# A change to a kernel

A Trainium2 kernel in raw Bass. Each change is traced through the code before it is run; then its result is given, and at the end why.

## The inputs

The reference program's inputs, by name, type and shape:

~~~text
x: float32 [128, 64, 256]
adj: float32 [64, 64]
L0_gnn_Wg0: float32 [256, 256]
L0_gnn_bg0: float32 [256]
L0_gnn_Wg1: float32 [256, 256]
L0_gnn_bg1: float32 [256]
L0_gnn_Wih: float32 [4, 1024, 256]
L0_gnn_Whh: float32 [4, 1024, 256]
L0_gnn_bih: float32 [4, 1024]
L0_gnn_bhh: float32 [4, 1024]
L1_gnn_W1: float32 [256, 512]
L1_gnn_W2: float32 [512, 1024]
L1_gnn_W3: float32 [1024, 256]
L2_gnn_W1: float32 [256, 128]
L2_gnn_b1: float32 [128]
L2_gnn_W2: float32 [128, 256]
L2_gnn_b2: float32 [256]
L3_gnn_W_lin: float32 [256, 256]
L3_gnn_W_val: float32 [256, 256]
L3_gnn_a: float32 [4, 64]
L3_gnn_W_out: float32 [256, 256]
L3_gnn_src: int32 [512]
L3_gnn_dst: int32 [512]
~~~

## The kernel

This version passes the check below. Parts that the changes do not touch are left out, as marked.

~~~python
from contextlib import ExitStack
import concourse.bass as bass
from concourse import mybir
ALU = mybir.AluOpType
ACT = mybir.ActivationFunctionType
F32 = mybir.dt.float32
BF16 = mybir.dt.bfloat16
F32R = mybir.dt.float32r
I32 = mybir.dt.int32
AX_X = mybir.AxisListType.X
BATCH, T, D = 128, 64, 256
P = 128
GB = 16
NGRP = BATCH // GB
GT = GB * T
TILES = GT // P
HALF = TILES // 2
HN = HALF * P
EDGES = 512
HEADS = 4
CH = EDGES // P
ROWS = GB * HEADS
NH = T // 2
LN_EPS = 1e-5
TINY = 1e-30
MAX_SKIP = 4
SECTIONS = 32
MID = T // 2
PASSES = 5
class Laplacian:
    def __init__(self, sb, sem):
        N = T
# ... lines 33 to 56 left out
STEPS_A_TURN = 8
def reflect(nc, dve, link, lap, row_ps, w_ps, k):
    N = T
    v = nc.vector
    M, V, Vr, Wr, OH, MK, sc, k1, junk = lap.M, lap.V, lap.Vr, lap.Wr, lap.OH, lap.MK, lap.sc, lap.k1, lap.junk
    link(v.tensor_scalar(OH[:, :], lap.iota[:, 0:N], k1[:, 0:1], None, ALU.is_equal), wait=False)
    link(v.tensor_scalar(MK[:, :], lap.iota[:, 0:N], k1[:, 0:1], None, ALU.is_gt))
    dve.wait_ge(lap.row_ok, k + 1)
    link(v.tensor_tensor(Vr[:, :], row_ps, MK[:, :], ALU.mult), wait=False)
    link(v.tensor_tensor_reduce(junk[:, 0, :], row_ps, OH[:, :], 1.0, 0.0, ALU.mult, ALU.add,
                                 sc[:, 11:12]))
# ... lines 68 to 78 left out
    link(v.scalar_tensor_tensor(sc[:, 16:17], sc[:, 15:16], sc[:, 15:16], sc[:, 12:13], ALU.mult,
                                 ALU.add))
    link(v.reciprocal(sc[:, 17:18], sc[:, 16:17]), wait=False)
    link(v.tensor_scalar(sc[:, 18:19], sc[:, 12:13], 2.0 * TINY, 2.0, ALU.is_gt, ALU.mult))
    link(v.tensor_tensor(sc[:, 19:20], sc[:, 17:18], sc[:, 18:19], ALU.mult), wait=False)
    link(v.tensor_tensor_reduce(junk[:, 2, :], M[:, :], V[:, :], 1.0, 0.0, ALU.mult, ALU.add,
                                 sc[:, 20:21]))
    link(v.tensor_tensor(sc[:, 21:22], sc[:, 20:21], sc[:, 19:20], ALU.mult))
    v.tensor_scalar(lap.DG[:, :], lap.ident[0:N, 0:N], sc[0:N, 21:22], None, ALU.mult).then_inc(lap.dg_ok, 1)
    link(v.tensor_tensor_reduce(junk[:, 3, :], V[:, :], lap.neg_id[:, :], 1.0, 0.0, ALU.mult, ALU.add,
                                 sc[:, 22:23]), wait=False)
    link(v.tensor_tensor(sc[:, 23:24], sc[:, 21:22], lap.is_q[:, :], ALU.mult))
    dve.wait_ge(lap.w_ok, k + 1)
# ... lines 92 to 95 left out
    link(v.tensor_tensor_reduce(junk[:, 5, :], Wr[:, :], lap.neg_id[:, :], 1.0, sc[:, 23:24], ALU.mult,
                                 ALU.add, sc[:, 26:27]), wait=False)
    link(v.scalar_tensor_tensor(M[:, :], Wr[:, :], sc[:, 22:23], M[:, :], ALU.mult, ALU.add))
    link(v.scalar_tensor_tensor(M[:, :], V[:, :], sc[:, 26:27], M[:, :], ALU.mult, ALU.add), wait=False)
    link(v.tensor_scalar(k1[:, :], k1[:, :], 1.0, None, ALU.add))
    v.tensor_scalar(lap.SEL[:, :], lap.pidx[0:N, :], k1[0:N, 0:1], -1.0, ALU.subtract, ALU.is_equal).then_inc(lap.sel_ok, 1)
def prepare(nc, dram, keep):
    N = T
    with ExitStack() as ctx:
        def sb(name, shape, dt=F32):
            return ctx.enter_context(nc.sbuf_tensor(name, shape, dt))
        def sem(name):
            return ctx.enter_context(nc.semaphore(name))
        ps = ctx.enter_context(nc.psum_tensor("ps_prep", [P, 8, 512], F32))
# ... lines 110 to 126 left out
        def _(sp):
            for half in range(2):
                rows = slice(half * N, half * N + N)
                sp.dma_start(adj[rows, :], dram["adj"]).then_inc(loaded, 16)
                sp.dma_start(adjT[rows, :], dram["adjT"]).then_inc(loaded, 16)
            keep["load_weights"](sp, "layer 0")
        @block.gpsimd
        def _(pool):
            nc.gpsimd.iota(pidx[:, :], pattern=[[0, P]], base=0, channel_multiplier=1).then_inc(made, 1)
            nc.gpsimd.iota(iota_i[:, :], pattern=[[1, P]], base=0, channel_multiplier=0).then_inc(made, 1)
            nc.gpsimd.memset(lap.half_pow[:, :], 0.5).then_inc(made, 1)
            nc.gpsimd.memset(lap.mhalf_pow[:, :], -0.5).then_inc(made, 1)
            nc.gpsimd.memset(ones[:, :], 1.0).then_inc(made, 1)
            pool.wait_ge(made, 5)
            pool.wait_ge(pw_in, 1)
            nc.gpsimd.tensor_tensor(sc[:, 1:2], sc[:, 0:1], lap.mhalf_pow[:, 0:1], ALU.pow).then_inc(pw_out, 1)
        @block.tensor
        def _(pe):
            pe.wait_ge(tr_in, 1)
            nc.tensor.matmul(ps[0:N, 7, 0:N], ones[:, 0:N], DG[:, :], start=True, stop=True)
            nc.tensor.matmul(ps[0:N, 7, N:2 * N], ones[:, 0:N], adjT[0:N, :], start=True, stop=True)\
                .then_inc(tr_out, 1)
        @block.vector
        def _(dve):
            done = [0]
            def link(ins):
                done[0] += 1
                ins.then_inc(link_s, 1)
                dve.wait_ge(link_s, done[0])
# ... lines 156 to 167 left out
            for half in range(2):
                r = slice(half * N, half * N + N)
                v.tensor_copy(bda[r, r], adjT[r, :])
                link(v.tensor_tensor(bdw[r, r], adjT[r, :], adjT[r, :], ALU.mult))
            link(v.tensor_reduce(sc[:, 5:6], adj[:, :], AX_X, ALU.add))
            link(v.tensor_reduce(sc[:, 6:7], adjT[:, :], AX_X, ALU.add))
            link(v.memset(OH[:, :], 0.0))
            for half in range(2):
# ... lines 176 to 202 left out
class EdgeData:
    def __init__(self, sb, sem):
        N = T
# ... lines 206 to 242 left out
def eigenvectors(nc, dram, keep):
    N = T
    with ExitStack() as ctx:
        def sb(name, shape, dt=F32):
            return ctx.enter_context(nc.sbuf_tensor(name, shape, dt))
        def sem(name):
            return ctx.enter_context(nc.semaphore(name))
# ... lines 250 to 253 left out
        ps = ctx.enter_context(nc.psum_tensor("ps_e", [P, 8, 512], F32))
        D_ = sb("Drow", [P, N])
        E_all = sb("Erow", [P, N])
        nE2_all = sb("nE2", [P, N])
        D_end = sb("D_end", [P, MID])
        nE2_end = sb("nE2_end", [P, MID])
        pair_sum = sb("pair_sum", [P, P])
        DL = sb("DL", [P, MID, SECTIONS])
        neg = sb("neg", [P, MID, SECTIONS])
        halves = sb("halves", [P, 2, SECTIONS])
        lam = sb("lam", [P, SECTIONS])
        steps = sb("steps", [P, SECTIONS])
# ... lines 266 to 268 left out
        PD = sb("PD", [N, N, 8])
        QP = sb("QP", [N, N, 8])
        nE2P = sb("nE2P", [N, N, 8])
        nEP = sb("nEP", [N, N, 2])
        RP = sb("RP", [N, N, 2])
        ZP = sb("ZP", [N, N, 2])
        gam = sb("gam", [N, N])
        dlt = sb("dlt", [N, N])
        Z = sb("Z", [N, N])
        BE = sb("BEc", [N, 32, 6])
        BC = sb("BCc", [N, 32, 6])
        BZ = sb("BZc", [N, 32, 6])
        BM = sb("BMc", [N, 32, 6])
# ... lines 282 to 285 left out
        ms = sem("ms_link")
# ... lines 287 to 289 left out
        E = keep["edges"]
# ... lines 291 to 333 left out
            def made(ins):
                done[0] += 1
                ins.then_inc(prep, 1)
                pool.wait_ge(prep, done[0])
# ... lines 338 to 361 left out
        def edge_products(pe):
            mm = nc.tensor.matmul
            pe.wait_ge(aa_in, 1)
            mm(ps[0:N, 0, :], adjT[:, :], DST[0:N, :], start=True, stop=True).then_inc(aa_ps, 1)
            pe.wait_ge(z_in, 1)
            mm(ps[:, 1, :], ones[:, :], ES[0:N, :], start=True, stop=True).then_inc(z_ps, 1)
        def edge_logarithms(act):
            a = nc.scalar.activation
            act.wait_ge(aa_ps, 1)
            a(ES[0:N, :], ps[0:N, 0, :], ACT.Copy).then_inc(aa_sb, 1)
            act.wait_ge(z_ps, 1)
            act.wait_ge(w_in, B_DMAS * 16)
            act.wait_ge(const, 5)
            a(LOGA[:, :], ps[:, 1, :], ACT.Ln, bias=eps[:, 0:1])
        block = ctx.enter_context(nc.Block())
        @block.sync
        def _(sp):
            load(sp)
        @block.scalar
        def _(act):
            edge_logarithms(act)
        @block.gpsimd
        def _(pool):
            constants(pool)
            pool.wait_ge(pw_in, 1)
            nc.gpsimd.tensor_tensor(st_lanes[0:N, 11:12], st_lanes[0:N, 10:11], lap.mhalf_pow[0:N, 0:1], ALU.pow).then_inc(pw_out, 1)
        @block.tensor
        def _(pe):
# ... lines 390 to 393 left out
            with pe.Fori(0, PASSES) as it:
                pe.wait_ge(halves_in, it + 1)
                nc.tensor.matmul(ps[:, 7, 0:2 * SECTIONS], pair_sum[:, :], halves[:, :, :], start=True, stop=True)\
                    .then_inc(halves_out, 1)
            edge_products(pe)
# ... lines 399 to 406 left out
        def _(dve):
            done = [0]
            st = st_lanes
            def link(ins, wait=True):
                done[0] += 1
                ins.then_inc(link_s, 1)
                if wait:
                    dve.wait_ge(link_s, done[0])
            v = nc.vector
            link(v.tensor_tensor(MK[0:N, :], iota[0:N, 0:N], pidx_f[0:N, 0:N], ALU.subtract))
            link(v.tensor_scalar(MK[0:N, :], MK[0:N, :], -1.0, None, ALU.is_equal))
            link(v.tensor_tensor(SEL[:, 0:N], M[0:N, :], MK[0:N, :], ALU.mult))
            v.tensor_tensor(DG[:, :], M[0:N, :], ident[0:N, 0:N], ALU.mult).then_inc(tr_in, 1)
            dve.wait_ge(tr_out, 1)
            link(v.tensor_copy(D_[:, :], ps[:, 2, 0:N]))
            link(v.tensor_copy(E_all[:, :], ps[:, 2, N:2 * N]))
            link(v.tensor_copy(QT2[:, 0:N], ps[0:N, 3, N:P]))
            link(v.tensor_copy(QT2[:, N:P], ps[0:N, 3, N:P]))
            for half in range(2):
                r = slice(half * N, half * N + N)
                link(v.tensor_copy(pair_sum[r, :].rearrange("p (b n) -> p b n", n=N),
                                   ident[r, r].rearrange("p (o n) -> p o n", o=1).to_broadcast([N, 2, N])))
            aE, G, t0 = Vr[:, :], V[:, :], Wr[:, :]
            link(v.scalar_tensor_tensor(aE, E_all[:, :], -1.0, E_all[:, :], ALU.mult, ALU.max))
            link(v.tensor_tensor(t0, E_all[:, :], E_all[:, :], ALU.mult))
            link(v.tensor_scalar(nE2_all[:, :], t0, TINY, -1.0, ALU.max, ALU.mult))
            link(v.tensor_copy(G, aE))
            link(v.tensor_tensor(G[:, 1:N], aE[:, 1:N], aE[:, 0:N - 1], ALU.add))
            link(v.tensor_tensor(t0, D_[:, :], G, ALU.subtract))
            link(v.tensor_reduce(st[:, 0:1], t0, AX_X, ALU.min))
            link(v.tensor_tensor(t0, D_[:, :], G, ALU.add))
            link(v.tensor_reduce(st[:, 1:2], t0, AX_X, ALU.max))
            link(v.tensor_tensor(st[:, 2:3], st[:, 1:2], st[:, 0:1], ALU.subtract))
            link(v.tensor_scalar(st[:, 3:4], st[:, 2:3], 1.002, 1e-6, ALU.mult, ALU.add))
            link(v.scalar_tensor_tensor(st[:, 0:1], st[:, 3:4], -1e-3, st[:, 0:1], ALU.mult, ALU.add))
            link(v.tensor_scalar(st[:, 4:5], st[:, 3:4], 1.0 / (SECTIONS + 1), None, ALU.mult))
            link(v.tensor_scalar(steps[:, :], iota[:, 0:SECTIONS], 1.0, None, ALU.add))
            v.tensor_copy(D_end[0:N, :], D_[0:N, 0:MID])
            v.tensor_copy(nE2_end[0:N, :], nE2_all[0:N, 0:MID])
            v.tensor_copy(D_end[N:P, :], D_[N:P, N - 1:MID - 1:-1])
            v.tensor_copy(nE2_end[N:P, :], nE2_all[N:P, N - 2:MID - 2:-1])
            lane = st[:, 8:9]
            link(v.tensor_scalar(lane, is_q[:, :], float(N), pidx_f[:, 0:1], ALU.mult, ALU.add))
            PER = 2 * (MID - 1) + 15
            with dve.Fori(0, PASSES) as it:
                base = dve.snap(it * PER)
                n = [0]
                def mlink(ins, wait=True):
                    n[0] += 1
                    ins.then_inc(ms, 1)
                    if wait:
                        dve.wait_ge(ms, base + n[0])
                mlink(v.tensor_scalar(lam[:, :], steps[:, :], st[:, 4:5], st[:, 0:1], ALU.mult, ALU.add))
                mlink(v.tensor_tensor(DL[:, :, :], col(D_end[:, :]).to_broadcast([P, MID, SECTIONS]),
                                      lam[:, :].rearrange("p (o f) -> p o f", o=1).to_broadcast([P, MID, SECTIONS]),
                                      ALU.subtract))
                for j in range(1, MID):
                    mlink(v.reciprocal(rc[:, :], DL[:, j - 1, :]))
                    mlink(v.scalar_tensor_tensor(DL[:, j, :], rc[:, :], nE2_end[:, j - 1:j], DL[:, j, :], ALU.mult,
                                                 ALU.add))
                mlink(v.tensor_copy(halves[0:N, 0, :], DL[0:N, MID - 1, :]), wait=False)
                mlink(v.reciprocal(halves[N:P, 0, :], DL[N:P, MID - 1, :]))
                mlink(v.tensor_scalar(halves[N:P, 0, :], halves[N:P, 0, :], nE2_end[N:P, MID - 1:MID], None, ALU.mult))
                mlink(v.tensor_scalar(halves[:, 0, :], halves[:, 0, :], 1e30, -1e30, ALU.min, ALU.max), wait=False)
                mlink(v.tensor_scalar(neg[:, :, :], DL[:, :, :], 0.0, None, ALU.is_lt))
                mlink(v.tensor_reduce(halves[0:N, 1, :], neg[0:N, 0:MID - 1, :].rearrange("p k f -> p f k"), AX_X,
                                      ALU.add), wait=False)
                mlink(v.tensor_reduce(halves[N:P, 1, :], neg[N:P, :, :].rearrange("p k f -> p f k"), AX_X, ALU.add))
                dve.sem_inc(halves_in, 1)
                dve.wait_ge(halves_out, it + 1)
                mlink(v.tensor_scalar(rc[:, :], ps[:, 7, 0:SECTIONS], 0.0, None, ALU.is_lt))
                mlink(v.tensor_tensor(cnt[:, :], rc[:, :], ps[:, 7, SECTIONS:2 * SECTIONS], ALU.add))
                mlink(v.tensor_scalar(lam[:, :], cnt[:, :], lane, None, ALU.is_le))
                mlink(v.tensor_reduce(st[:, 5:6], lam[:, :], AX_X, ALU.add))
                mlink(v.scalar_tensor_tensor(st[:, 0:1], st[:, 5:6], st[:, 4:5], st[:, 0:1], ALU.mult, ALU.add))
                mlink(v.tensor_scalar(st[:, 4:5], st[:, 4:5], 1.0 / (SECTIONS + 1), None, ALU.mult))
                assert n[0] == PER, n[0]
            lamc = st[:, 6:7]
            link(v.scalar_tensor_tensor(lamc, st[:, 4:5], 0.5 * (SECTIONS + 1), st[:, 0:1], ALU.mult, ALU.add))
            v.tensor_scalar(DG[:, :], ident[0:N, 0:N], lamc[0:N], None, ALU.mult).then_inc(tr_in, 1)
            K = N - 1
            aE, E_, nE2, st = aE[0:N], E_all[0:N], nE2_all[0:N], st_lanes[0:N]
            link(v.memset(PD[:, :, :], 1.0))
            link(v.memset(nE2P[:, :, :], 0.0))
            link(v.memset(nEP[:, :, :], 0.0))
            link(v.memset(BE[:, :, :], 0.0))
            link(v.tensor_scalar(PD[:, :, 0], D_[0:N, :], st[:, 6:7], None, ALU.subtract))
            v.tensor_copy(PD[:, :, 1], PD[:, ::-1, 0])
            v.tensor_copy(nE2P[:, 0:K, 0], nE2[:, 0:K])
            v.tensor_copy(nE2P[:, 0:K, 1], nE2[:, K - 1::-1])
            link(v.tensor_scalar(nEP[:, 0:K, 0], E_[:, 0:K], -1.0, None, ALU.mult))
            v.tensor_copy(nEP[:, 0:K, 1], nEP[:, K - 1::-1, 0])
            chains = [(15, -1, 16, 15), (16, 1, 16, 15), (31, -1, 32, 31), (32, 1, 32, 31), (47, -1, 16, 47),
                      (48, 1, 16, 47)]
            def part(c):
                start, way, size, seam = chains[c]
                last = start + way * (size - 1)
                if way > 0:
                    return slice(start, start + size), slice(start, start + size - 1), size, seam
                stop = last - 1 if last else None
                return slice(start, stop, -1), slice(start - 1, stop, -1), size, seam
            for c in range(6):
                rows, between, size, seam = part(c)
                v.tensor_copy(PD[:, 0:size, 2 + c], PD[:, rows, 0])
                link(v.tensor_copy(BE[:, 0:size - 1, c], E_[:, between]))
                link(v.tensor_tensor(PD[:, 0, 2 + c:3 + c], PD[:, 0, 2 + c:3 + c], aE[:, seam:seam + 1],
                                     ALU.subtract))
            link(v.tensor_tensor(nE2P[:, 0:MID, 2:8], BE[:, :, :], BE[:, :, :], ALU.mult))
            link(v.tensor_scalar(nE2P[:, 0:MID, 2:8], nE2P[:, 0:MID, 2:8], TINY, -1.0, ALU.max, ALU.mult))
            link(v.tensor_copy(QP[:, 0, :], PD[:, 0, :]))
            for k in range(1, N):
                w = 8 if k < MID else 2
                link(v.reciprocal(rc[0:N, 0:w], QP[:, k - 1, 0:w]))
                link(v.tensor_tensor(rc[0:N, 8:8 + w], rc[0:N, 0:w], nE2P[:, k - 1, 0:w], ALU.mult))
                link(v.tensor_tensor(QP[:, k, 0:w], rc[0:N, 8:8 + w], PD[:, k, 0:w], ALU.add))
            link(v.tensor_scalar(QP[:, :, 0:2], QP[:, :, 0:2], 1e30, -1e30, ALU.min, ALU.max))
            v.reciprocal(BM[:, :, :], QP[:, 0:MID, 2:8])
            link(v.reciprocal(RP[:, :, :], QP[:, :, 0:2]))
            v.tensor_scalar(BM[:, :, :], BM[:, :, :], 1e30, -1e30, ALU.min, ALU.max)
            link(v.tensor_scalar(RP[:, :, :], RP[:, :, :], 1e30, -1e30, ALU.min, ALU.max))
            v.tensor_tensor(BM[:, :, :], BM[:, :, :], BE[:, :, :], ALU.mult)
            link(v.tensor_tensor(RP[:, :, :], RP[:, :, :], nEP[:, :, :], ALU.mult))
            link(v.tensor_tensor(gam[:, :], QP[:, :, 0], QP[:, ::-1, 1], ALU.add))
            link(v.tensor_tensor(gam[:, :], gam[:, :], PD[:, :, 0], ALU.subtract))
            link(v.scalar_tensor_tensor(gam[:, :], gam[:, :], -1.0, gam[:, :], ALU.mult, ALU.max))
            link(v.tensor_reduce(st[:, 7:8], gam[:, :], AX_X, ALU.min))
            link(v.tensor_scalar(dlt[:, :], gam[:, :], st[:, 7:8], None, ALU.is_le))
            link(v.tensor_copy(ZP[:, :, 0], dlt[:, :]))
            link(v.tensor_copy(ZP[:, :, 1], dlt[:, ::-1]))
            link(v.memset(BC[:, 0, :], 1.0))
            for j in range(K - 1, -1, -1):
                link(v.tensor_tensor(rc[0:N, 0:2], RP[:, j, :], ZP[:, j + 1, :], ALU.mult))
                up = K - j
                if up < MID:
                    link(v.tensor_tensor(BC[:, up, :], BC[:, up - 1, :], BM[:, up - 1, :], ALU.mult), wait=False)
                link(v.tensor_tensor(ZP[:, j, :], rc[0:N, 0:2], ZP[:, j, :], ALU.add))
            link(v.tensor_tensor(Z[:, :], ZP[:, :, 0], ZP[:, ::-1, 1], ALU.add))
# ... lines 544 to 550 left out
            for c in range(6):
                rows, _, size, _ = part(c)
                link(v.tensor_copy(BZ[:, 0:size, c], gam[:, rows]), wait=False)
            link(v.tensor_scalar(BC[:, :, :], BC[:, :, :], 1e18, -1e18, ALU.min, ALU.max))
            link(v.tensor_tensor(BC[:, :, :], BC[:, :, :], BC[:, :, :], ALU.mult))
            link(v.tensor_reduce(st[:, 20:26], BZ[:, :, :].rearrange("p j c -> p c j"), AX_X, ALU.max))
            link(v.tensor_tensor(BM[:, :, :], BZ[:, :, :],
                                 st[:, 20:26].rearrange("p (o c) -> p o c", o=1).to_broadcast([N, 32, 6]),
                                 ALU.is_ge))
            link(v.tensor_tensor(BM[:, :, :], BM[:, :, :], BZ[:, :, :], ALU.mult))
            link(v.tensor_tensor(BM[:, :, :], BM[:, :, :], BC[:, :, :], ALU.mult))
            link(v.tensor_reduce(st[:, 26:32], BM[:, :, :].rearrange("p j c -> p c j"), AX_X, ALU.add))
            mx = st[:, 20:26].rearrange("p (b s) -> p b s", s=2)
            q2 = st[:, 26:32].rearrange("p (b s) -> p b s", s=2)
# ... lines 565 to 574 left out
            link(v.tensor_tensor(r_at, r2, Z[:, 15:48:16], ALU.add))
            link(v.tensor_reduce(st[:, 48:49], Z[:, 0:N:16], AX_X, ALU.add))
            link(v.tensor_scalar(st[:, 41:42], st[:, 48:49], -1.0, None, ALU.mult))
            dve.wait_ge(tr_out, 2)
            link(v.tensor_copy(dlt[:, :], ps[0:N, 4, 0:N]))
            link(v.tensor_tensor(dlt[:, :], dlt[:, :], dlt[:, :], ALU.mult))
            link(v.tensor_reduce(st[:, 49:50], dlt[:, :], AX_X, ALU.max))
            link(v.tensor_scalar(st[:, 50:51], st[:, 49:50], (8 * 2.0 ** -24) ** 2, None, ALU.mult))
            link(v.tensor_tensor(r2, r_at, r_at, ALU.mult))
# ... lines 584 to 593 left out
            def choose(out, flag, yes, no):
                link(v.tensor_tensor(st[:, 62:63], yes, no, ALU.subtract))
                link(v.scalar_tensor_tensor(out, st[:, 62:63], flag, no, ALU.mult, ALU.add))
# ... lines 597 to 612 left out
def col(ap):
    return ap.rearrange("p (n o) -> p n o", o=1)
def settle(eng, passed):
    eng.sem_inc(passed, 1)
FIRST = (0, 0)
def at(turn, per, n):
    j, k = turn
    return add(j * (2 * per), k * per + n)
def add(base, n):
    return base + n
def layer_norm(nc, eng, link, ln_value, rows, stats, mv, var, rstd, var_ready, rstd_ready, passed):
    row_statistics(nc, eng, link, rows, stats, mv, var, var_ready, passed)
    return scale_rows(nc, eng, ln_value, rows, mv, rstd, rstd_ready)
def row_statistics(nc, eng, link, rows, stats, mv, var, var_ready, passed):
    v = nc.vector
    for t in range(HALF):
        ins = v.bn_stats(stats[:, t, :], rows[:, t, :])
    link(ins)
    settle(eng, passed)
    for t in range(HALF):
        ins = v.bn_aggr(mv[:, t, :], stats[:, t, :])
    link(ins)
    v.tensor_scalar(var[:, :], mv[:, :, 1], LN_EPS, None, ALU.add).then_inc(var_ready, 1)
def scale_rows(nc, eng, ln_value, rows, mv, rstd, rstd_ready):
    v = nc.vector
    eng.wait_ge(rstd_ready, ln_value[0] + 1)
    for t in range(HALF):
        ins = v.tensor_scalar(rows[:, t, :], rows[:, t, :], mv[:, t, 0:1], rstd[:, t:t + 1], ALU.subtract, ALU.mult)
    return ins
def lstm_units():
    units = [(1, tile, 0, fc) for tile in range(2) for fc in range(2)]
    for p in range(2, MAX_SKIP + 1):
        units += [(p, 0, step, fc) for step in range(p) for fc in range(2)]
    return units
UNITS = lstm_units()
FIRST_UNIT = {p: min(u for u, x in enumerate(UNITS) if x[0] == p) for p in range(1, MAX_SKIP + 1)}
def gates_of(step):
    return (0, 2, 3) if step == 0 else (0, 2, 1, 3)
def f_count(u):
    return sum(1 for x in UNITS[:u] if x[2] > 0)
def windows(buf, kc, p, tile, step):
    if p == 1:
        return buf[:, kc, tile * 512:(tile + 1) * 512]
    nw = T // p
    return buf[:, kc, :].rearrange("q (b t) -> q b t", t=T)[:, :, step:step + (nw - 1) * p + 1:p]
def width(p):
    return 512 if p == 1 else GB * (T // p)
def cells(ap, p):
    w = ap[:, 0:width(p)]
    return w if p == 1 else w.rearrange("q (b w) -> q b w", b=GB)
def layers_0_1(nc, dram, keep):
    with ExitStack() as ctx:
        def sb(name, shape, dt=F32):
            return ctx.enter_context(nc.sbuf_tensor(name, shape, dt))
        def sem(name):
            return ctx.enter_context(nc.semaphore(name))
        w = keep["w"]
        ps = ctx.enter_context(nc.psum_tensor("ps_a", [P, 8, 512], F32))
        X = sb("a_x", [P, TILES, D])
        XR = sb("a_xr", [P, TILES, D])
        AXT = sb("a_axt", [P, 2, GT])
        Y = sb("a_y", [P, TILES, D])
        arena = sb("a_arena", [P, 16384])
        H1T = arena[:, 0:2048].rearrange("p (c n) -> p c n", c=2)
        HT = arena[:, 2048:4096].rearrange("p (c n) -> p c n", c=2)
        HB = arena[:, 4096:6144].rearrange("p (c n) -> p c n", c=2)
        GATE = arena[:, 6144:10240].rearrange("p (f g n) -> p f g n", f=2, g=4)
        C = arena[:, 10240:11264].rearrange("p (f n) -> p f n", f=2)
        HS = arena[:, 11264:13312].rearrange("p (s f n) -> p s f n", s=2, f=2)
        TMP = arena[:, 13312:13824]
        S1 = arena[:, 0:4096].rearrange("p (t n) -> p t n", t=TILES)
        WS = arena[:, 4096:8192].rearrange("p (h c n) -> p h c n", h=2, c=4)
# ... lines 685 to 692 left out
        HH = STEPS_A_TURN
        HH_EARLY = 2
        ROW_AT = [4, 9, 16, 21, 26, 31, 36, 41]
        W_AT = [7, 12, 19, 24, 29, 34, 39, 44]
# ... lines 697 to 723 left out
        NU = len(UNITS)
        NF = f_count(NU)
        LN_CALLS = 4
# ... lines 727 to 743 left out
        def _(pool):
            nc.gpsimd.memset(mhalf[:, :], -0.5).then_inc(const, 1)
            pool.wait_ge(const, 1)
            with pool.Fori(0, NGRP) as i:
                for n in range(LN_CALLS):
                    pool.wait_ge(var_ready, i * LN_CALLS + (n + 1))
                    nc.gpsimd.tensor_tensor(rstd[:, :], var[:, :], mhalf[:, :], ALU.pow).then_inc(rstd_ready, 1)
                    if n == 1:
                        for q in range(HH):
                            pool.wait_ge(lap.n2_ok, i * HH + (q + 1))
                            nc.gpsimd.tensor_tensor(lap.sc[:, 4:5], lap.sc[:, 3:4], lap.half_pow[:, :], ALU.pow)\
                                .then_inc(lap.nrm_ok, 1)
        @block.tensor
        def _(pe):
            mm = nc.tensor.matmul
            def reflect_row(i, q):
                pe.wait_ge(lap.sel_ok, i * HH + (q + 1))
                mm(row_ps[q], lap.SEL[:, :], lap.M[0:T, :], start=True, stop=True).then_inc(lap.row_ok, 1)
            def reflect_w(i, q):
                pe.wait_ge(lap.dg_ok, i * HH + (q + 1))
                mm(w_ps[q], lap.ones[:, :], lap.DG[:, :], start=True, stop=True).then_inc(lap.w_ok, 1)
            def reflection_slot(i, n):
                if n in ROW_AT:
                    reflect_row(i, ROW_AT.index(n))
                if n in W_AT:
                    reflect_w(i, W_AT.index(n))
            def mix_nodes(h, src, fcs, banks, mat, tok):
                for c in range(fcs):
                    for t in range(HALF):
                        last = mm(ps[:, banks + c, t * P:(t + 1) * P], src[:, tok + t, c * P:(c + 1) * P], mat[:, :],
                                  start=True, stop=True)
                return last
            keep["weights_wait"](pe, "layer 0")
            with pe.Fori(0, NGRP) as i:
# ... lines 778 to 781 left out
                for h in range(2):
                    pe.wait_ge(ax_sb, i * 2 + (h + 1))
                    for oc in range(2):
                        o = ps[:, 4 * h + 2 + oc, :]
                        mm(o, w["bg0"][0:1, oc * P:(oc + 1) * P], w["rowsum"][0:1, :], start=True, stop=False)
                        for kc in range(2):
                            last = mm(o, w["Wg0"][:, kc, oc * P:(oc + 1) * P], AXT[:, kc, h * HN:(h + 1) * HN],
                                      start=False, stop=(kc == 1))
                    last.then_inc(h1_ps, 1)
                for h in range(2):
# ... lines 792 to 803 left out
                for u, (p, tile, step, _) in enumerate(UNITS):
# ... lines 805 to 808 left out
                    def gates(fc, weights, kcs, rhs, first, final):
                        for g in gates_of(step):
                            for kc in kcs:
                                last = mm(ps[:, 4 * fc + g, 0:n], weights[:, kc, g * D + fc * P:g * D + (fc + 1) * P],
                                          rhs(kc), start=(first and kc == kcs[0]), stop=(final and kc == kcs[-1]))
                        return last
                    def x_part(fc, kcs):
                        return gates(fc, w["Wih"][:, p - 1], kcs, lambda kc: windows(src, kc, p, tile, step),
                                     kcs[0] == 0, step == 0 and kcs[-1] == 1)
# ... lines 818 to 832 left out
                    else:
# ... lines 834 to 837 left out
                        for fc in range(2):
                            gates(fc, w["Whh"][:, p - 2], [0, 1], lambda kc: HS[:, (step - 1) % 2, kc, 0:n], False,
                                  True).then_inc(gates_ps, 1)
                def to_tokens(h, fc):
                    for t in range(HALF):
                        last = nc.tensor.transpose(
                            ps[:, 4 * h + t // 2, (t % 2) * D + fc * P:(t % 2) * D + (fc + 1) * P],
                            HB[:, fc, (4 * h + t) * P:(4 * h + t + 1) * P], ident[:, :])
                    return last
# ... lines 847 to 853 left out
                def wx(h):
                    pe.wait_ge(x1_sb, i * 2 + (h + 1))
                    mix_nodes(h, XR, 2, 4 * h + 2, bdw, 4 * h).then_inc(wx_ps, 1)
                def s1(h):
                    pe.wait_ge(wx_sb, i * 2 + (h + 1))
                    for t in range(HALF):
                        for kc in range(2):
                            last = mm(ps[:, 4 * h + t, :], AXT[:, kc, (4 * h + t) * P:(4 * h + t + 1) * P],
                                      w["W1"][:, kc, :], start=(kc == 0), stop=(kc == 1))
                    last.then_inc(s1_ps, 1)
                def ws(h):
                    pe.wait_ge(s1_sb, i * 2 + (h + 1))
                    mix_nodes(h, S1, 4, 4 * h, bdw, 4 * h).then_inc(ws_ps, 1)
# ... lines 867 to 926 left out
                    def gate(g, func):
                        b = (p - 1) * 8 + 2 * g + fc
                        return a(GATE[:, fc, g, 0:n], ps[:, 4 * fc + g, 0:n], func, bias=w["bias"][:, b:b + 1])
# ... lines 930 to 936 left out
                def wx(h):
                    act.wait_ge(wx_ps, i * 2 + (h + 1))
                    a(AXT[:, :, h * HN:(h + 1) * HN], ps[:, 4 * h + 2:4 * h + 4, :], ACT.Copy).then_inc(wx_sb, 1)
                def s1(h):
                    act.wait_ge(s1_ps, i * 2 + (h + 1))
                    a(S1[:, 4 * h:4 * h + 4, :], ps[:, 4 * h:4 * h + 4, :], ACT.Relu).then_inc(s1_sb, 1)
                def ws(h):
                    act.wait_ge(ws_ps, i * 2 + (h + 1))
                    a(WS[:, h, :, :], ps[:, 4 * h:4 * h + 4, :], ACT.Copy).then_inc(ws_sb, 1)
# ... lines 946 to 960 left out
        def _(dve):
# ... lines 962 to 966 left out
            with dve.Fori(0, NGRP) as i:
                turn = dve.snap(i * per)
                n_own = [0]
                def link(ins, wait=True):
                    n_own[0] += 1
                    ins.then_inc(own, 1)
                    if wait:
                        dve.wait_ge(own, turn + n_own[0])
                for h in range(2):
# ... lines 976 to 1022 left out
def across(row, n):
    return row[:, :].rearrange("p (o d) -> p o d", o=1).to_broadcast([P, n, D])
def layers_2_3(nc, dram, keep):
    N = T
    RING = 4
    with ExitStack() as ctx:
        def sb(name, shape, dt=F32):
            return ctx.enter_context(nc.sbuf_tensor(name, shape, dt))
        def sem(name):
            return ctx.enter_context(nc.semaphore(name))
        ps = ctx.enter_context(nc.psum_tensor("ps_b", [P, 8, 512], F32))
        ident, bdu, bdut = keep["ident"], keep["bd_U"], keep["bd_UT"]
        E = keep["edges"]
# ... lines 1036 to 1042 left out
        FT = sb("b_ft", [P, 2, GT])
        HT = sb("b_ht", [P, GT])
        Y = sb("b_y", [P, TILES, D])
        QH = sb("b_q_high", [P, 2, TILES, D], F32R)
        QL = sb("b_q_low", [P, 2, TILES, D], F32R)
        VAL = sb("b_values", [P, 2, TILES, D])
        ABS = sb("b_abs", [P, 2, EDGES])
        LR = sb("b_lrelu", [P, 2, 2, EDGES])[:, :, :, :]
        EX = sb("b_ex", [ROWS, EDGES])
        JUNK = 8
# ... lines 1053 to 1055 left out
        EXT = sb("b_ext", [P, CH, ROWS])
        RD = sb("b_rd", [N, ROWS])
        AT = sb("b_at", [P, CH, ROWS])
        ATH = sb("b_at_high", [P, CH, ROWS], F32R)
        ATL = sb("b_at_low", [P, CH, ROWS])
        PROH = sb("b_pro_high", [P, RING, 8, N], F32R)
        PROL = sb("b_pro_low", [P, RING, 8, N], F32R)
        PT = sb("b_pt", [P, 2, HEADS, N])
# ... lines 1064 to 1088 left out
        LN_CALLS = 4
        SPECTRAL_AT = [2, 3, 4, 5, 8, 9, 10, 11]
        STATISTICS_AT = [6, 12]
        SCALE_AT = [7, 13]
        def product(eng, v, turn, t, c, pro, part, pro_sb):
            q = t * CH + c
            if q >= RING:
                eng.wait_ge(pt_ps, at(turn, TILES * CH, q - RING + 1))
            v.tensor_tensor(pro[:, q % RING, :, :],
                            SRCT[:, c, :].rearrange("p (o n) -> p o n", o=1).to_broadcast([P, 8, N]),
                            col(part[:, c, 8 * t:8 * t + 8]).to_broadcast([P, 8, N]), ALU.mult).then_inc(pro_sb, 1)
# ... lines 1100 to 1118 left out
            def row_scales(turn, n):
                pool.wait_ge(var_ready, at(turn, LN_CALLS, n))
                g.tensor_tensor(rstd[:, :], var[:, :], mhalf[:, :], ALU.pow).then_inc(rstd_ready, 1)
            def queries(turn, par):
                for h in range(2):
                    pool.wait_ge(qv_sb, at(turn, 2, h + 1))
                    g.tensor_tensor(QL[:, par, 4 * h:4 * h + 4, :], Y[:, 4 * h:4 * h + 4, :],
                                    QH[:, par, 4 * h:4 * h + 4, :].bitcast(F32), ALU.subtract).then_inc(ql_sb, 1)
            def one_turn(turn, nxt, par):
                if nxt:
                    row_scales(turn, 3)
                    row_scales(turn, 4)
                    queries(nxt, 1 - par)
                pool.wait_ge(at_sb, at(turn, 1, 1))
                for t in range(TILES):
                    for c in range(1, CH):
                        product(pool, g, turn, t, c, PROL, ATL, prol_sb)
                row_scales(turn, 5 if nxt else 3)
                row_scales(turn, 6 if nxt else 4)
# ... lines 1138 to 1147 left out
        def _(pe):
# ... lines 1149 to 1195 left out
            def pairs(turn, par, b):
                r = slice((b % 2) * N, (b % 2 + 1) * N)
                if b >= 2:
                    pe.wait_ge(lr_sb, at(turn, GB, b - 1))
                for c in range(2):
                    o = ps[:, 2 * (b % 2) + c, :]
                    mm(o, QH[r, par, b // 2, c * P:(c + 1) * P], GS[r, :], start=True, stop=False)
                    last = mm(o, QL[r, par, b // 2, c * P:(c + 1) * P], GS[r, :], start=False, stop=True)
                last.then_inc(pair_ps, 1)
            def scores(turn, b):
                pe.wait_ge(lr_sb, at(turn, GB, b + 1))
                if b == 0:
                    pe.wait_ge(fin_read, at(turn, 2, 2))
                for c in range(2):
                    col0 = ROWS - HEADS - HEADS * b
                    last = mm(ps[:, 4, :], APAD[:, c, col0:col0 + P], LR[:, b % 2, c, :],
                              start=(b == 0 and c == 0), stop=(b == GB - 1 and c == 1))
                last.then_inc(score_ps, 1)
            def softmax(turn):
                pe.wait_ge(m_sb, at(turn, 1, 1))
                nc.tensor.transpose(ps[0:NH, 5, 0:P], m[:, :], ident[:, :]).then_inc(mT_ps, 1)
                pe.wait_ge(mT_sb, at(turn, 1, 1))
                mm(ps[0:ROWS, 6, :], mT[:, 0:ROWS], SRClo, start=True, stop=False)
                mm(ps[0:ROWS, 6, :], mT[:, ROWS:P], SRChi[:, :], start=False, stop=True).then_inc(mg_ps, 1)
                pe.wait_ge(ex_sb, at(turn, 1, 1))
                settle(pe, pe_passed)
# ... lines 1222 to 1234 left out
            def node_matrices(turn, t):
                if t >= 2:
                    pe.wait_ge(pt_sb, at(turn, TILES, t - 1))
                for c in range(CH):
                    q = t * CH + c
                    pe.wait_ge(proh_sb, at(turn, TILES * CH, q + 1))
                    mm(ps[:, t % 2, :], DSTT[:, c, :], PROH[:, q % RING, :, :], start=(c == 0), stop=False)
                    if c == 0:
                        pe.wait_ge(prol0_sb, at(turn, TILES, t + 1))
                    else:
                        pe.wait_ge(prol_sb, at(turn, TILES * (CH - 1), t * (CH - 1) + c))
                    mm(ps[:, t % 2, :], DSTT[:, c, :], PROL[:, q % RING, :, :], start=False, stop=(c == CH - 1))\
                        .then_inc(pt_ps, 1)
            def values(turn, par, t):
                pe.wait_ge(pt_sb, at(turn, TILES, t + 1))
                if t >= 2:
                    pe.wait_ge(yt_sb, at(turn, TILES, t - 1))
                for b in range(2):
                    r = slice(b * N, (b + 1) * N)
                    for c in range(2):
                        last = mm(ps[:, 2 + 2 * (t % 2) + b, c * P:(c + 1) * P],
                                  VAL[r, par, t, c * P:(c + 1) * P], PT[r, t % 2, 2 * c:2 * c + 2, :],
                                  start=True, stop=True)
                last.then_inc(yt_ps, 1)
# ... lines 1259 to 1299 left out
            def spectral(turn, h, step):
                if step == 0:
                    act.wait_ge(ux_ps, at(turn, 2, h + 1))
                    a(FT[:, :, h * HN:(h + 1) * HN], ps[:, 5:7, :], ACT.Copy).then_inc(ux_sb, 1)
                elif step == 1:
                    act.wait_ge(hid_ps, at(turn, 2, h + 1))
                    a(HT[:, h * HN:(h + 1) * HN], ps[:, 7, :], ACT.Relu, bias=b1[:, 0:1]).then_inc(hid_sb, 1)
            def queries(turn, par):
                for h in range(2):
                    act.wait_ge(xt_ps, at(turn, 2, h + 1))
                    a(FT[:, :, h * HN:(h + 1) * HN], ps[:, 2 * h:2 * h + 2, :], ACT.Copy).then_inc(xt_sb, 1)
                for h in range(2):
                    act.wait_ge(qv_ps, at(turn, 2, h + 1))
                    b = 4 * (1 - h)
                    a(Y[:, 4 * h:4 * h + 4, :], ps[:, b:b + 4, 0:D], ACT.Copy)
                    a(QH[:, par, 4 * h:4 * h + 4, :], ps[:, b:b + 4, 0:D], ACT.Copy)
                    a(VAL[:, par, 4 * h:4 * h + 4, :], ps[:, b:b + 4, D:2 * D], ACT.Copy).then_inc(qv_sb, 1)
# ... lines 1317 to 1362 left out
        def _(dve):
# ... lines 1364 to 1367 left out
            def link(ins):
                n_own[0] += 1
                ins.then_inc(own, 1)
                dve.wait_ge(own, add(link_base[0], n_own[0]))
            def residual(h, dst, banks, x):
                link(v.tensor_tensor(dst[:, 4 * h:4 * h + 4, :], x[:, 4 * h:4 * h + 4, :],
                                     ps[:, banks:banks + 2, :].rearrange("p b (t n) -> p (b t) n", n=D), ALU.add))
            def spectral(turn, par, h, step):
                if step == 2:
                    dve.wait_ge(o2_ps, at(turn, 2, h + 1))
                    v.tensor_tensor(Y[:, 4 * h:4 * h + 4, :],
                                    ps[:, 5:7, :].rearrange("p b (t n) -> p (b t) n", n=D), across(b2, HALF),
                                    ALU.add).then_inc(o2_sb, 1)
                elif step == 3:
                    dve.wait_ge(x3_ps, at(turn, 2, h + 1))
                    if h == 0:
                        dve.wait_ge(stored, at(turn, 16, 16))
                    residual(h, XR2[:, par, :, :], 5, X)
            def statistics(turn, par, h):
                row_statistics(nc, dve, link, XR2[:, par, 4 * h:4 * h + 4, :], stats, mv, var, var_ready, dve_passed)
            def scale(turn, par, h):
                scale_rows(nc, dve, [h if turn is FIRST else at(turn, LN_CALLS, h - 2)],
                           XR2[:, par, 4 * h:4 * h + 4, :], mv, rstd, rstd_ready).then_inc(x3_sb, 1)
            def leaky_relu(turn, b):
                dve.wait_ge(abs_sb, at(turn, GB, b + 1))
                if b >= 2:
                    dve.wait_ge(score_ps, at(turn, GB, b - 1))
                v.scalar_tensor_tensor(LR[:, b % 2, :, :], ps[:, 2 * (b % 2):2 * (b % 2) + 2, :], 0.6,
                                       ABS[:, :, :], ALU.mult, ALU.add).then_inc(lr_sb, 1)
            def one_turn(turn, nxt, par):
                XR = XR2[:, par, :, :]
# ... lines 1399 to 1422 left out
                v.reciprocal(RD[:, :], RD[:, :]).then_inc(rd_sb, 1)
                dve.wait_ge(rg_ps, at(turn, 1, 1))
                link(v.tensor_tensor(AT[:, :, :], EXT[:, :, :],
                                     ps[:, 6, 0:CH * ROWS].rearrange("p (c r) -> p c r", c=CH), ALU.mult))
                link(v.tensor_copy(ATH[:, :, :], AT[:, :, :]))
                v.tensor_tensor(ATL[:, :, :], AT[:, :, :], ATH[:, :, :].bitcast(F32), ALU.subtract).then_inc(at_sb, 1)
                dve.wait_ge(at_sb, at(turn, 1, 1))
                for t in range(TILES):
                    for c in range(CH):
                        product(dve, v, turn, t, c, PROH, ATH[:, :, :].bitcast(F32), proh_sb)
                        if c == 0:
                            product(dve, v, turn, t, c, PROL, ATL, prol0_sb)
                for h in range(2):
                    dve.wait_ge(fin_ps, at(turn, 2, h + 1))
                    residual(h, XR, 4 + 2 * h, XR)
                    dve.sem_inc(fin_read, 1)
                for h in range(2):
                    rows = XR[:, 4 * h:4 * h + 4, :]
                    if nxt:
                        leaky_relu(nxt, 2 * h)
                    row_statistics(nc, dve, link, rows, stats, mv, var, var_ready, dve_passed)
                    if nxt:
                        leaky_relu(nxt, 2 * h + 1)
                    scale_rows(nc, dve, [at(turn, LN_CALLS, (4 if nxt else 2) + h)], rows, mv, rstd, rstd_ready)\
                        .then_inc(fin_sb, 1)
            n_own, link_base = [0], [0]
            for h in range(2):
                spectral(FIRST, 0, h, 2)
                spectral(FIRST, 0, h, 3)
                statistics(FIRST, 0, h)
                scale(FIRST, 0, h)
            for b in range(4):
                leaky_relu(FIRST, b)
            first, per = n_own[0], keep["dve_links_b"]
            with dve.Fori(0, NGRP // 2 - 1) as j:
                n_own[0], link_base[0] = first, dve.snap(j * (2 * per))
                one_turn((j, 0), (j, 1), 0)
                one_turn((j, 1), (j, 2), 1)
                assert n_own[0] == first + 2 * per, n_own[0] - first
            j = NGRP // 2 - 1
            link_base[0] = (j - 1) * 2 * per
            one_turn((j, 0), (j, 1), 0)
            one_turn((j, 1), None, 1)
B_DMAS = 20
def build(nc, x, adj, adjT, Wg0, bg0, Wg1, bg1, WihT, WhhT, bih, bhh, L1_W1, L1_W2, L1_W3, L2_W1, L2_b1, L2_W2, L2_b2,
          W_linT, W_valT, W_outT, a, src, dst, src_col,
          dst_col, out):
    dram = dict(x=x, adj=adj, adjT=adjT, L2_W1=L2_W1, L2_b1=L2_b1, L2_W2=L2_W2, L2_b2=L2_b2, W_linT=W_linT,
                W_valT=W_valT, W_outT=W_outT, a=a, src=src, dst=dst, src_col=src_col,
                dst_col=dst_col, out=out)
    dram["x2"] = nc.dram_tensor("x2_scratch", (BATCH * T, D), F32).ap()
    with ExitStack() as ctx:
        keep = {n: ctx.enter_context(nc.sbuf_tensor(n, [P, P], F32))
                for n in ("ident", "bd_adjT", "bd_wT", "bd_U", "bd_UT")}
        keep["lap"] = Laplacian(lambda n, sh, dt: ctx.enter_context(nc.sbuf_tensor(n, sh, dt)),
                                lambda n: ctx.enter_context(nc.semaphore(n)))
        keep["lap"].ident = keep["ident"]
        weights_in = {n: ctx.enter_context(nc.semaphore("weights_in_" + n.replace(" ", "")))
                      for n in ("layer 0", "lstm", "layer 1")}
        stored_credit = 0
        def wait_stored(eng, stored, i):
            eng.wait_ge(stored, i * 16 + 16)
        keep["wait_stored"] = wait_stored
        with ExitStack() as ctx_w:
            def sb(name, shape):
                return ctx_w.enter_context(nc.sbuf_tensor(name, shape, F32))
            w = dict(bg0=sb("w_bg0", [1, D]), rowsum=sb("w_rowsum", [1, HN]), Wg0=sb("w_g0", [P, 2, D]),
                     Wg1=sb("w_g1", [P, 2, D]), bg1=sb("w_bg1", [P, D]), Wih=sb("w_ih", [P, MAX_SKIP, 2, 4 * D]),
                     Whh=sb("w_hh", [P, MAX_SKIP - 1, 2, 4 * D]), bias=sb("w_bias", [P, 32]),
                     bih=sb("w_bih", [P, 32]), W1=sb("w_1", [P, 2, 512]), W2=sb("w_2", [P, 4, 1024]),
                     W3=sb("w_3", [P, 8, D]))
            keep["w"] = w
            by_rows = "(c p) n -> p c n"
            loads = {
                "layer 0": [(w["bg0"][:, :], bg0.rearrange("(o d) -> o d", o=1)),
                            (w["Wg0"][:, :, :], Wg0.rearrange(by_rows, p=P)),
                            (w["Wg1"][:, :, :], Wg1.rearrange(by_rows, p=P)),
                            (w["bg1"][:, :], bg1.rearrange("(o d) -> o d", o=1).to_broadcast([P, D])),
                            (w["bias"][:, :], bih), (w["bih"][:, :], bhh)],
                "lstm": [(w["Wih"][:, p, :, :], WihT[p].rearrange(by_rows, p=P)) for p in range(MAX_SKIP)] +
                        [(w["Whh"][:, p - 1, :, :], WhhT[p].rearrange(by_rows, p=P)) for p in range(1, MAX_SKIP)],
                "layer 1": [(w["W1"][:, :, :], L1_W1.rearrange(by_rows, p=P)),
                            (w["W2"][:, :, :], L1_W2.rearrange(by_rows, p=P)),
                            (w["W3"][:, :, :], L1_W3.rearrange(by_rows, p=P))]}
            def load_weights(sp, part):
                for d, s in loads[part]:
                    sp.dma_start(d, s).then_inc(weights_in[part], 16)
            keep["load_weights"] = load_weights
            keep["weights_wait"] = lambda eng, part: eng.wait_ge(weights_in[part], 16 * len(loads[part]))
            keep["dve_links_a"] = LINKS_A
            prepare(nc, dram, keep)
            layers_0_1(nc, dram, keep)
        keep["dve_links_b"] = LINKS_B
        keep["edges"] = EdgeData(lambda n, sh, dt=F32: ctx.enter_context(nc.sbuf_tensor(n, sh, dt)),
                                 lambda n: ctx.enter_context(nc.semaphore(n)))
        eigenvectors(nc, dram, keep)
        layers_2_3(nc, dram, keep)
LINKS_A = 24 + 24 * STEPS_A_TURN
LINKS_B = 18
_OUT = (BATCH, T, D)
def kernel(**inputs):
    import numpy as _np
    import concourse.bacc as _bacc
    from concourse import mybir as _mybir
    from concourse.bass_utils import run_bass_kernel_spmd as _run
    i = {k: _np.asarray(v) for k, v in inputs.items()}
    def by_chunk(b):
        return b.reshape(MAX_SKIP, 8, P).transpose(2, 0, 1).reshape(P, MAX_SKIP * 8)
    laid = dict(
        x=i["x"].reshape(BATCH * T, D), adj=i["adj"], adjT=i["adj"].T, Wg0=i["L0_gnn_Wg0"], bg0=i["L0_gnn_bg0"],
        Wg1=i["L0_gnn_Wg1"], bg1=i["L0_gnn_bg1"], WihT=i["L0_gnn_Wih"].transpose(0, 2, 1),
        WhhT=i["L0_gnn_Whh"].transpose(0, 2, 1), bih=by_chunk(i["L0_gnn_bih"]), bhh=by_chunk(i["L0_gnn_bhh"]),
        L1_W1=i["L1_gnn_W1"], L1_W2=i["L1_gnn_W2"], L1_W3=i["L1_gnn_W3"], L2_W1=i["L2_gnn_W1"],
        L2_b1=i["L2_gnn_b1"], L2_W2=i["L2_gnn_W2"], L2_b2=i["L2_gnn_b2"], W_linT=i["L3_gnn_W_lin"].T,
        W_valT=i["L3_gnn_W_val"].T, W_outT=i["L3_gnn_W_out"].T, a=i["L3_gnn_a"], src=i["L3_gnn_src"],
        dst=i["L3_gnn_dst"], src_col=i["L3_gnn_src"].reshape(-1, P).T, dst_col=i["L3_gnn_dst"].reshape(-1, P).T)
    nc = _bacc.Bacc("TRN2", target_bir_lowering=False, num_devices=1)
    arrays, args = {}, {}
    for name, a in laid.items():
        a = _np.ascontiguousarray(a)
        arrays[f"in_{name}"] = a
        args[name] = nc.dram_tensor(f"in_{name}", a.shape, _mybir.dt.from_np(a.dtype), kind="ExternalInput").ap()
    out = nc.dram_tensor("out_0", (BATCH * T, D), _mybir.dt.float32, kind="ExternalOutput").ap()
# ... lines 1546 to 1549 left out
~~~

## The check

Each version is built for the chip and then run in the instruction-level simulator with its race detector on. The run must end, and the outputs must be finite and agree with the reference within bounds. A version can fail by a data race, a semaphore race, a deadlock, NaN or inf, wrong values, a read of memory that it has not written, or a refusal by the build. The simulator fills memory that was never written with NaN and refuses most reads of bytes that still belong to an earlier tile.

## Change 1, to the kernel above

~~~diff
--- before.py
+++ after.py
@@ -465,13 +465,12 @@
                     mlink(v.scalar_tensor_tensor(DL[:, j, :], rc[:, :], nE2_end[:, j - 1:j], DL[:, j, :], ALU.mult,
                                                  ALU.add))
                 mlink(v.tensor_copy(halves[0:N, 0, :], DL[0:N, MID - 1, :]), wait=False)
+                mlink(v.memset(DL[0:N, MID - 1, :], 1.0), wait=False)
                 mlink(v.reciprocal(halves[N:P, 0, :], DL[N:P, MID - 1, :]))
                 mlink(v.tensor_scalar(halves[N:P, 0, :], halves[N:P, 0, :], nE2_end[N:P, MID - 1:MID], None, ALU.mult))
                 mlink(v.tensor_scalar(halves[:, 0, :], halves[:, 0, :], 1e30, -1e30, ALU.min, ALU.max), wait=False)
                 mlink(v.tensor_scalar(neg[:, :, :], DL[:, :, :], 0.0, None, ALU.is_lt))
-                mlink(v.tensor_reduce(halves[0:N, 1, :], neg[0:N, 0:MID - 1, :].rearrange("p k f -> p f k"), AX_X,
-                                      ALU.add), wait=False)
-                mlink(v.tensor_reduce(halves[N:P, 1, :], neg[N:P, :, :].rearrange("p k f -> p f k"), AX_X, ALU.add))
+                mlink(v.tensor_reduce(halves[:, 1, :], neg[:, :, :].rearrange("p k f -> p f k"), AX_X, ALU.add))
                 dve.sem_inc(halves_in, 1)
                 dve.wait_ge(halves_out, it + 1)
                 mlink(v.tensor_scalar(rc[:, :], ps[:, 7, 0:SECTIONS], 0.0, None, ALU.is_lt))
@@ -1479,7 +1478,6 @@
         keep["lap"].ident = keep["ident"]
         weights_in = {n: ctx.enter_context(nc.semaphore("weights_in_" + n.replace(" ", "")))
                       for n in ("layer 0", "lstm", "layer 1")}
-        stored_credit = 0
         def wait_stored(eng, stored, i):
             eng.wait_ge(stored, i * 16 + 16)
         keep["wait_stored"] = wait_stored
~~~

### Trace

1. The diff, hunk by hunk.
 - Bisection loop, added: `memset(DL[0:N, MID - 1, :], 1.0)`, `wait=False`, on the Vector queue. It touches DL partitions 0..63, row 31, and adds one increment to `ms`.
 - Bisection loop, replaced: two `tensor_reduce` calls (lower half over `neg[0:N, 0:MID - 1]`, upper half over `neg[N:P, :]`) become one over `neg[:, :, :]` into `halves[:, 1, :]`. One `ms` increment goes, and it was a `wait=False` one.
 - `build`: the local `stored_credit = 0` is removed.

2. Does the `ms` count still match `PER = 2 * (MID - 1) + 15`? With MID = 32, PER = 77. The new order is lam 1, DL 2, and 31 trips of two, reaching 64. Then copy 65, memset 66, reciprocal 67, scale 68, clamp 69, neg 70, reduce 71. After the matmul come rc 72, cnt 73, lam 74, st5 75, st0 76, st4 77. The assertion holds. Pass `it` = 0 has base 0, `it` = 2 has base 154, and `it` = 4 has base 308 and ends at 385. No wait target lies beyond the increments issued before it.

3. Can a wait on `ms` be met by the wrong increments? The wait after the reciprocal asks for base + 67, so the copy, memset and reciprocal must all have incremented. Every increment comes from the Vector engine, with none from elsewhere. A total of 67 needs all three completions, whatever their relative order. The same arithmetic covers clamp 69 and neg 70 at the wait for 70. The wait after the reduce asks for 71.

4. Is the memset ordered with the earlier write and reads of its bytes? The last recurrence trip is j = 31: `DL[:, j, :]` is written by `scalar_tensor_tensor` and waited at 64, so write-after-write is closed. The copy at 65 reads `DL[0:N, 31, :]` and has `wait=False`; the memset at 66 overwrites those 64 x 32 values. That is write-after-read with no semaphore between.

5. Could the copy therefore pick up 1.0? Both sit on one Vector queue, and the Trainium skill's PSUM page calls that queue strict FIFO. Its VectorE page warns only of same-engine read-after-write: a later read overtaking writes still in the pipe. Here the earlier instruction reads and the later one writes. The copy consumes its input at the front of the pipe, and the memset's values leave at the end of the same pipe after the copy's. For 32 fp32 values the two-port mode would read row elements 0..15 and 16..31 together, both inside the copy's own stream. That page also says an instruction not held may start early, but this does not put its writes ahead of an older stream's reads. The skill states no explicit write-after-read guarantee, so a small doubt about the detector remains.

6. Does the reciprocal collide with the memset? It reads `DL[N:P, MID - 1, :]`, partitions 64..127; the memset writes 0..63. They are disjoint. It writes `halves[N:P]`, while the copy writes `halves[0:N]`, also disjoint.

7. Does `neg` see the memset? The wait at 67 includes 66, and the wait at 68 follows. `neg` at 70 reads all of DL after that. Row 31 of the lower half holds 1.0, so `is_lt 0.0` gives 0.

8. Are the counts unchanged? Lower half before: sum of rows 0..30; now rows 0..31 with row 31 zero, the same number. Upper half: rows 0..31 both before and after. The lower pivot's value was already saved in `halves[0:N, 0, :]` by the copy, so its sign still reaches `ps[:, 7, 0:SECTIONS]` through `pair_sum`.

9. Is the new reduce legal and ordered? Input view is [128, 32, 32] with a stride on the last axis, output [128, 32] fp32, both SBUF, both starting at partition 0. The old calls used the same rearrangement. `neg` is waited at 70, and that count includes clamp 69. The reduce is waited at 71 before `dve.sem_inc(halves_in, 1)`, so TensorE reads finished `halves`. The overwrite in the next pass follows `wait_ge(halves_out, it + 1)`.

10. Does the 1.0 left in DL leak? The next pass rewrites all of `DL[:, :, :]` at 2 before the recurrence reads it. After pass 4 the printed eigenvector code uses PD, QP and `st`, not DL. There is no tensor input in the memset, so no hang clause applies to it.

11. Is `stored_credit` read? `wait_stored` uses `i * 16 + 16`, and `build` is printed without the name elsewhere. Removing it changes no instruction.

12. Weighing: counts, sums and visibility all close. The riskiest access is the memset over the row the unwaited copy reads. In-order streaming on one Vector queue orders it, and the wait at 67 closes it for later readers. The forecast is a pass, with residual risk of a race report on that pair.

Verdict before the run: it passes the check (chance of passing: 85 in 100).

### Result

The version failed with a data race.

~~~text
RaceCondition: Single-core race (core 0)
WRITE(DL) without proper synchronization with prior op READ(DL) which is DVE instruction #3253, but this WRITE is only synchronized with DVE instructions through #3252.
Prior Instruction I-2959 : DVE TensorCopy wait:S[ms_link]>=R[DVE_tmp_2956] out=[dt.float32@halves_set:[[64, 64], [1, 32]]] in=[dt.float32@DL_set+992:[[1024, 64], [1, 32]]]  update:S[ms_link]++1
Current Instruction I-2960 : DVE Memset out=[dt.float32@DL_set+992:[[1024, 64], [1, 32]]] mode=Const constant=1065353216  update:S[ms_link]++1
~~~

## Trying a fix

Step 4 found the pair: copy I-2959 (#3253) reads DL, and memset I-2960 overwrites it, synchronized only through #3252. Step 5 wrongly let queue order stand for completion. The added memset exposes the copy's `wait=False`; a wait for the copy must precede the memset.

~~~diff
--- before.py
+++ after.py
@@ -465,5 +465,5 @@
                     mlink(v.scalar_tensor_tensor(DL[:, j, :], rc[:, :], nE2_end[:, j - 1:j], DL[:, j, :], ALU.mult,
                                                  ALU.add))
-                mlink(v.tensor_copy(halves[0:N, 0, :], DL[0:N, MID - 1, :]), wait=False)
+                mlink(v.tensor_copy(halves[0:N, 0, :], DL[0:N, MID - 1, :]))
                 mlink(v.memset(DL[0:N, MID - 1, :], 1.0), wait=False)
                 mlink(v.reciprocal(halves[N:P, 0, :], DL[N:P, MID - 1, :]))
~~~

The Vector queue now waits for `ms` to reach base + 65 before the memset, so the copy's read has finished. Increments are unchanged and `PER` stays 77. The memset shares no partitions with the reciprocal, and the wait at 67 orders it before `neg`. The clamp and `neg` touch different tensors, and 70 counts both before the reduce. The remaining risk is a fault that the early stop hid; it looks small. Chance of passing: 95 in 100.

The patched version passed the check.

The run confirms that waiting for the copy at base + 65 removes the race, with `PER` still 77 and the outputs within bounds; the patched version was not run on a chip. The patch cures the fault and keeps the single reduce. The removal of `stored_credit` was not tested alone.

## Why change 1 failed

The race report sets the rule: on the Vector engine, a write over bytes that an earlier Vector instruction reads needs a wait or an explicit drain before it that covers that read. Before the change, the waited reciprocal followed the copy, and DL was next written in the following pass. Harm on a chip is unclear. By the held model on the Trainium skill's VectorE page the memset is not held: it and the copy start their outputs at partition 0.

The trace in hindsight. Step 5 went wrong. It closed the pair on "one Vector queue" being "strict FIFO" and on "The copy consumes its input at the front of the pipe", an inference about the pipe that stood in for a completion wait. FIFO issue is not a completion wait. Step 4 had already written "write-after-read with no semaphore between", which was the finding.

Step 12 repeats the error in "In-order streaming on one Vector queue orders it". Its other clause, "the wait at 67 closes it for later readers", is true but does nothing for the copy, which comes before the memset. Step 8's claim that the pivot was "already saved" leans on the same unproved order.

The printed code shows the gap: with `wait=False`, `mlink` skips `dve.wait_ge`, and the copy and memset are adjacent. The counts in steps 2 and 3 and the sums in step 8 hold; the patched version keeps every count and adds one wait.

To carry over. When an instruction is inserted on the Vector engine behind one that no wait covers yet, compare its output with the earlier instruction's inputs as well as its output, and its inputs with the earlier output; if they overlap, find a completion wait or an explicit drain between the two that covers the earlier one, as queue order does not satisfy this check.
